# A change to a kernel

A Trainium2 kernel in Tile. Each change is traced through the code before it is run; then its result is given, and at the end why.

## The inputs

The reference program's inputs, by name, type and shape:

~~~text
x: float32 [8, 16, 256, 256]
L0_conv_weights: float32 [3, 3, 16, 8, 16]
L1_conv_base_weight: float32 [16, 16, 9, 9]
L1_conv_spline_weight: float32 [16, 16, 9, 9, 8]
L1_conv_spline_scaler: float32 [16, 16, 9, 9]
L1_conv_bias_weight: float32 [16]
L2_conv_Wq: float32 [256, 256]
L2_conv_bq: float32 [256]
L2_conv_Wk: float32 [256, 256]
L2_conv_bk: float32 [256]
L2_conv_Wv: float32 [256, 256]
L2_conv_bv: float32 [256]
L3_conv_weight: float32 [16, 16, 3, 3]
~~~

## The kernel

This version passes the check below. Parts that the changes do not touch are left out, as marked.

~~~python
import heapq
from contextlib import ExitStack
import numpy as np
import concourse.bass as bass
import concourse.tile as tile
from concourse import mybir
from concourse._compat import with_exitstack
F32 = mybir.dt.float32
AF = mybir.ActivationFunctionType
ALU = mybir.AluOpType
AX = mybir.AxisListType
PSUM = bass.MemoryType.PSUM
DRAM = bass.MemoryType.DRAM
B, C, H, W = 8, 16, 256, 256
P = 128
WP = W + 2
# ... lines 17 to 23 stand in the diff
    hi, lo = p // 16, p % 16
    fold = np.stack([h * 16 + lo[:, None] == np.arange(32)[None, :] for h in range(2)], 1)
    unfold = np.zeros((4, 2, C, 2, 4, P), np.float32)
    for h in range(2):
        for k in range(4):
            unfold[k, h, :, h, k] = np.arange(C)[:, None] == lo[None, :]
    sel = np.stack([16 * g + 8 * h + hi[:, None] == np.arange(32)[None, :] for g in range(2) for h in range(2)], 1)
    spread = np.zeros((4, 2, 2, 8, 2, 2, 8, C), np.float32)
# ... lines 32 to 35 left out
    diff = np.zeros((B, C, C, B), np.float32)
    for i in range(C):
        for a in range(B - 1):
            diff[a, i, i, a] = 1.0
            diff[B - 1, i, i, a] = -1.0
        diff[:, i, i, B - 1] = 1.0 / B
    parts = {
        "pair": 0.5 * (p[:, None] // 2 == p[None, :] // 2),
        "diff": diff.reshape(P, P),
        "fold": fold.reshape(P, 2 * 32),
        "unfold": unfold.reshape(P, 8 * P),
        "sel": sel.reshape(P, 4 * 32),
        "spread": spread.reshape(P, 4 * P),
# ... lines 49 to 61 left out
    at = 0
    cols = []
    for name, a in parts.items():
        a = np.asarray(a, np.float32)
        _CONST[name] = (at, a.shape[1])
        at += a.shape[1]
        cols.append(a)
    return np.ascontiguousarray(np.concatenate(cols, 1))
def _padding():
    z = 1.5 - np.arange(P) % 4
    d = np.abs(np.abs(z) - 2)
# ... lines 73 to 83 stand in the diff
    step = np.float32(-(np.log(10000.0) / n))
    div = np.exp(np.arange(0, n, 2, dtype=np.float32) * step).astype(np.float32)
    ang = (pos * div).astype(np.float32)
    emb = np.zeros((C * n, n), np.float32)
    emb[:, 0::2] = np.sin(ang)
    emb[:, 1::2] = np.cos(ang)
    emb = emb.reshape(C, 2, P, 2, 8, 16)
    return np.ascontiguousarray(emb.transpose(2, 1, 0, 4, 3, 5)).reshape(P, 2, C, n)
def _layout(w0, bw, sw, sc, bias, wq, bq, wk, bk, wv, bv, w3):
    w0 = w0.reshape(3, 3, C, P)
    l0 = np.zeros((2, 2, 4, C, 2, P), np.float32)
# ... lines 95 to 99 left out
    l0 = l0.reshape(2, P, 2 * P).transpose(1, 0, 2)
    sw = sw.transpose(1, 4, 2, 3, 0).reshape(C, 2, 4, 81 * C).transpose(0, 2, 1, 3).reshape(64, 2 * 81 * C)
    sw = np.concatenate([sw, sw])
    sc = np.broadcast_to(sc.transpose(1, 2, 3, 0).reshape(1, C, 1, 81 * C), (2, C, 4, 81 * C)).reshape(P, 81 * C)
    bt = bw.transpose(1, 2, 3, 0).reshape(C, 9, 3, 3, C)
    main = np.zeros((4, C, 9, 3, 2, C), np.float32)
    for ro in range(2):
        for dh in range(3):
            main[ro + dh, :, :, :, ro] = bt[:, :, dh]
    main = np.tile(main.reshape(64, 9 * 96), (2, 1))
    b1 = np.tile(bias, 8).reshape(P, 1)
    qk = np.concatenate([wq.T, wk.T], 1).reshape(2, P, 512).transpose(1, 0, 2)
# ... lines 112 to 123 stand in the diff
    def __init__(self, kind, make):
        self.kind, self.make, self.tile, self.left = kind, make, None, 0
    def __call__(self):
        if self.tile is None:
            self.tile = self.make()
        return self.tile
TIMES = [
    -169.18, -34.09, -135.29, -133.06, -176.05, -184.62, -127.56, -65.38, -81.36, -72.21, -68.03, -394.02,
# ... lines 132 to 141 left out
class _Op:
    __slots__ = ("engine", "us", "run", "lag", "mode", "bufs", "after", "left", "rank")
class _Order:
# ... lines 145 to 148 left out
    def op(self, engine, us, run, reads, writes, lag=0.0, mode=None):
        o = _Op()
        o.engine, o.us, o.run, o.lag, o.mode = engine, us, run, lag, mode
        o.after = []
        before = {}
# ... lines 154 to 156 left out
        for k in writes:
            if k in self.wrote:
                before[self.wrote[k]] = 1
            before.update(dict.fromkeys(self.read.get(k, ())))
        before.pop(o, None)
        for k in reads:
            self.read.setdefault(k, []).append(o)
# ... lines 164 to 166 left out
        for b in before:
            b.after.append(o)
        o.left = len(before)
        o.bufs = list(dict.fromkeys(k[0] for k in [*reads, *writes] if isinstance(k[0], _Buf)))
        for b in o.bufs:
            b.left += 1
        return o
    def run(self, sets):
        ready = []
        for n, ops in enumerate(sets):
            for m, o in enumerate(reversed(ops), 1):
                at = n * self.period + self.times[-m] if n else -1000.0 - m
                o.rank = (at, n, -m)
                if not o.left:
                    heapq.heappush(ready, (o.rank, o))
        while ready:
            held = []
            while True:
                rank, o = heapq.heappop(ready)
                take = {}
                for b in o.bufs:
                    if b.tile is None:
                        take[b.kind] = take.get(b.kind, 0) + 1
                if all(self.free[kind] >= n for kind, n in take.items()):
                    break
                held.append((rank, o))
            for h in held:
                heapq.heappush(ready, h)
            for b in o.bufs:
                if b.tile is None:
# ... lines 197 to 199 left out
            for b in o.bufs:
                b.left -= 1
                self.free[b.kind] += not b.left
            for a in o.after:
# ... lines 204 to 206 left out
class _Net:
    def __init__(self, ctx, tc, d, out):
        self.tc, self.nc, self.d, self.out = tc, tc.nc, d, out
        self.const = ctx.enter_context(tc.tile_pool(name="const", bufs=1))
        self.dram = ctx.enter_context(tc.tile_pool(name="scratch", bufs=1, space=DRAM))
        nc = self.nc
        nc.scalar.preload_act_table_set("natural_log_exp_and_others")
        self.k = {}
        self.constants(self.const, "pair", "diff")
        self.d0 = self.dram.tile([(H + 2) * P * WP + 16], F32, name="d0")
# ... lines 217 to 223 stand in the diff
        at = _CONST[names[0]][0]
        n = sum(_CONST[name][1] for name in names)
        ct = pool.tile([P, n], F32, name=f"ct_{first}")
        self.nc.sync.dma_start(out=ct, in_=self.d["consts"][:, at : at + n])
        for name in names:
            a, w = _CONST[name]
            self.k[name] = ct[:, a - at : a - at + w]
    def rstd(self, pool, var, name):
# ... lines 232 to 234 left out
        nc.vector.tensor_scalar(v, var, EPS, None, ALU.add)
# ... lines 236 to 241 left out
        nc.vector.tensor_scalar(t, t, -0.5, 1.5, ALU.mult, ALU.add)
        nc.vector.tensor_tensor(r, r, t, ALU.mult)
        return r
    def combine(self, pool, psum, avg, mean, var, name):
        nc = self.nc
        n = mean.shape[1]
        ps = psum.tile([P, n], F32, name=f"{name}_pm", tag="gn")
        nc.tensor.matmul(ps, avg, mean, start=True, stop=True)
        m = pool.tile([P, n], F32, name=f"{name}_m")
        nc.vector.tensor_copy(m, ps)
# ... lines 252 to 254 left out
        nc.vector.tensor_tensor(e, e, var, ALU.add)
        ps2 = psum.tile([P, n], F32, name=f"{name}_pv", tag="gn")
        nc.tensor.matmul(ps2, avg, e, start=True, stop=True)
        return m, self.rstd(pool, ps2, name)
    def by_channel(self, pool, psum, m, r, name, sel="same_lo"):
# ... lines 260 to 263 left out
        ps = psum.tile([P, 2, 8], F32, name=f"{name}_pb_{sel}", tag="gn")
        nc.tensor.matmul(ps, self.k[sel], dg, start=True, stop=True)
        out = self.const.tile([P, 2, 8], F32, name=f"{name}_bc_{sel}")
        nc.vector.tensor_copy(out, ps)
        return out
    def stats_bc(self, st, name, sels=("same_lo",)):
        nc, tc = self.nc, self.tc
        pool = self.const
        with tc.tile_pool(name=f"{name}_ps", bufs=1, space=PSUM) as psum:
            mv = pool.tile([P, 2], F32, name=f"{name}_mv")
            nc.vector.bn_aggr(mv, st.rearrange("p n s -> p (n s)"))
            m, r = self.combine(pool, psum, self.k["pair"], mv[:, 0:1], mv[:, 1:2], name)
            return [self.by_channel(pool, psum, m, r, name, sel) for sel in sels]
    def stats0(self):
# ... lines 278 to 280 left out
        with tc.tile_pool(name="s0", bufs=3) as pool, tc.tile_pool(name="s0s", bufs=1) as one:
            st = one.tile([P, n * 8, 6], F32, name="st0")
            for i in range(n):
                t = pool.tile([P, cols], F32, name="xs")
                nc.sync.dma_start(out=t, in_=x[:, i * cols : (i + 1) * cols])
                for j in range(8):
                    nc.vector.bn_stats(st[:, i * 8 + j, :], t[:, j * 512 : (j + 1) * 512])
            with tc.tile_pool(name="g0_ps", bufs=1, space=PSUM) as psum:
                mv = one.tile([P, 2], F32, name="g0_mv")
                nc.vector.bn_aggr(mv, st.rearrange("p n s -> p (n s)"))
                m, r = self.combine(one, psum, self.k["pair"], mv[:, 0:1], mv[:, 1:2], "g0")
                wd = self.const.tile([P, P], F32, name="wd")
                nc.vector.tensor_scalar(wd, self.k["diff"], r, None, ALU.mult)
                pb = psum.tile([P, 1], F32, name="g0_pb", tag="gn")
# ... lines 295 to 298 left out
    def layer0(self, wd, bd, tiles=range(TILES)):
        nc, tc = self.nc, self.tc
        xf = self.d["x"].rearrange("b c h w -> (b c) (h w)")
        last = B - 1
        with ExitStack() as st:
            one = st.enter_context(tc.tile_pool(name="l0_one", bufs=1))
            self.constants(one, "fold", "ident")
            sbuf = st.enter_context(tc.tile_pool(name="l0_sb", bufs=2))
            psum = st.enter_context(tc.tile_pool(name="l0_ps", bufs=1, space=PSUM))
# ... lines 308 to 311 left out
            stats = self.const.tile([P, 2 * TILES, 6], F32, name="st1")
# ... lines 313 to 317 left out
            ROW = P * WP
            ring = []
            for i in range(2):
                t = one.tile([P, 4, WP], F32, name=f"dn{i}")
                nc.vector.memset(t, 0.0)
                ring.append(t)
            for row in (0, H + 1):
                nc.sync.dma_start(
                    out=self.d0[row * ROW : row * ROW + ROW].rearrange("(p w) -> p w", p=P), in_=ring[0][:, 0, :]
                )
                nc.sync.dma_start(
                    out=self.x1[row and 15, :, :, row and 9, row and 1, :].rearrange("b c w -> (b c) w"),
                    in_=ring[0][:, 0, 0:W],
                )
                nc.sync.dma_start(
                    out=self.x1p[:, row and 1, :, row and H // 2, :], in_=ring[0][:, 0, 0:W]
                )
            nc.sync.dma_start(out=self.d0[(H + 2) * ROW :].unsqueeze(0), in_=ring[0][0:1, 0, 0:16])
            places = dict(io=1, kt=2, v=6, sq=2, f=2, ls=2, e=2, rs=2, s=3, pr=2, dd=4)
            banks = dict(x=3, u=2)
            order = _Order({**places, **banks}, 61.05, TIMES)
            def buf(kind, shape, name=None):
                pool = psum if kind in banks else sbuf
                n = {**places, **banks}[kind]
                return _Buf(kind, lambda: pool.tile(shape, F32, name=name or kind, tag=kind, bufs=n))
            def prepare(i, op):
                xs = buf("io", [P, 2, 512], "xs")
                t = ring[i % 2]
                def fetch():
                    nc.sync.dma_start(
                        out=xs().rearrange("p h x -> p (h x)"), in_=xf[:, i * 1024 : i * 1024 + 1024]
                    )
                op("SP", 0.5, fetch, [], [(xs, 0)], lag=6.0)
                ps = buf("x", [P, 2, 512], "pd")
                def products():
                    for h in range(2):
                        nc.tensor.matmul(ps()[:, h], wd, xs()[:, h], start=True, stop=True)
                def move():
                    nc.scalar.activation(
                        t[:, :, 1 : 1 + W], ps().rearrange("p h (r w) -> p (h r) w", w=W), AF.Identity, bias=bd
                    )
                op("PE", 1.75, products, [(xs, 0)], [(ps, 0)], mode="full")
                op("ACT", 1.1, move, [(ps, 0)], [("ring", i % 2)])
                def put():
                    at = (1 + 4 * i) * ROW
                    nc.scalar.dma_start(
                        out=self.d0[at : at + 4 * ROW].rearrange("(r p w) -> p r w", r=4, p=P), in_=t
                    )
                op("ACT", 0.1, put, [("ring", i % 2)], [("d0", i)], lag=8.0)
            def work(i):
                ops = []
                def op(*a, **k):
                    ops.append(order.op(*a, **k))
                if i + 2 < TILES:
                    prepare(i + 2, op)
                kt = [buf("kt", [P, 8 * WP]) for _ in range(2)]
                for h in range(2):
                    for dx in range(2):
                        def fetch(h=h, dx=dx):
                            at = (4 * i + 2 * h) * ROW + dx
                            nc.sync.dma_start(
                                out=kt[h]()[dx * 64 : dx * 64 + 64],
                                in_=self.d0[at : at + 4 * ROW].rearrange("(p f) -> p f", f=8 * WP),
                            )
                        op("SP", 0.5, fetch, [("d0", i), ("d0", i + 2 * h - 1)], [(kt[h], dx)], lag=6.0)
                res = buf("io", [P, 2, 512], "res")
                v = [buf("v", [P, 8, 512]) for _ in range(2)]
                def votes(h, j, g):
                    ps = buf("x", [P, 2, 512], "cv")
                    def products():
                        t = kt[h]().rearrange("p (a w) -> p a w", a=8)
                        for n in range(2):
                            a = 4 * g + 2 * n
                            nc.tensor.matmul(ps()[:, n], w[:, 0, j, :], t[:, a : a + 2, 0:W], start=True, stop=False)
                        for n in range(2):
                            a = 4 * g + 2 * n
                            at = slice(n * 64, n * 64 + 64)
                            nc.tensor.matmul(
                                ps()[:, n], w[at, 1, j, :], t[at, a : a + 2, 2 - n : 2 - n + W], start=False, stop=True
                            )
                    def move():
                        nc.scalar.copy(
                            v[h]()[:, 4 * g : 4 * g + 4, j * W : j * W + W],
                            ps().rearrange("p n (a w) -> p (n a) w", w=W),
                        )
                    op("PE", 3.2, products, [(kt[h], 0), (kt[h], 1)], [(ps, 0), (v[h], "turn")], mode="votes")
                    op("ACT", 1.1, move, [(ps, 0)], [(v[h], g, j)])
# ... lines 405 to 410 left out
                def rows(ap):
                    return ap.rearrange("p (r w) -> p r w", w=W)
                def squash(s, read):
                    n2 = buf("u", [P, P], "n2")
                    f = buf("f", [P, 4, P])
                    for h in range(2):
                        sq = buf("sq", [P, 512])
                        def square(h=h, sq=sq):
                            nc.scalar.activation(rows(sq()), s(h), AF.Square)
                        def add(h=h, sq=sq):
# ... lines 421 to 444 left out
                def factor(f, h, also=()):
                    fb = buf("x", [P, 2, 512], "fb")
                    def products():
                        for b in also:
                            b()
                        for n in range(2):
                            for j in range(2):
                                at = slice(64 * j, 64 * j + 64)
                                nc.tensor.matmul(
                                    fb()[:, j, n * P : n * P + P],
                                    unfold[at, h, 2 * j + n, :],
                                    f()[at, 3],
                                    start=True,
                                    stop=True,
                                )
                    op("PE", 0.6, products, [(f, 3)], [(fb, 0)] + [(b, "taken") for b in also], mode="r64")
                    return fb
                def logits(s, read, f, before):
                    pl = buf("u", [P, 512], "pl")
                    for h in range(2):
# ... lines 465 to 468 left out
                        for g in range(2):
# ... lines 470 to 478 left out
                            def add(h=h, g=g, n=n, pr=pr):
                                for t in range(n):
                                    at = 32 * (0, 2, 1, 3)[t]
# ... lines 482 to 543 left out
                def weighted(rs):
                    s = buf("s", [P, 2, 2, W])
                    for h in range(2):
                        def term(images, h=h):
                            rb = [buf("x", [P, 2, 512], "rb") for _ in images]
                            def products():
                                for pair, r in zip(images, rb):
                                    for n, a in enumerate(pair):
                                        g, j = a // 4, (0, 2, 1, 3)[a % 4]
                                        at = slice(32 * j, 32 * j + 32)
                                        nc.tensor.matmul(
                                            r()[:, n], spread[at, g, h, :], rs()[at], start=True, stop=True
                                        )
# ... lines 557 to 568 left out
                        def add(out, a, b, us):
# ... lines 570 to 602 left out
                for h in range(2):
# ... lines 604 to 606 left out
                    def add(h=h):
# ... lines 608 to 630 left out
            first = []
# ... lines 632 to 636 left out
    def layer1(self, bc, bc4, images=range(B), strips=range(16)):
        nc, tc = self.nc, self.tc
        with ExitStack() as st:
            one = st.enter_context(tc.tile_pool(name="l1_one", bufs=1))
# ... lines 641 to 643 left out
            psum = st.enter_context(tc.tile_pool(name="l1_ps", bufs=1, space=PSUM))
# ... lines 645 to 671 left out
            stats = one.tile([P, 8, 16, 6], F32, name="st2")
            bases_ps = [psum.tile([P, 2, W], F32, name=f"ps1_{i}") for i in range(2)]
            bufs = dict(xr=3, d=3, a=3, e=3, res=4, rs=4, y=2, sq=3)
            def make(kind, shape):
                return (psum if kind == "sq" else sbuf).tile(shape, F32, name=f"{kind}1", tag=kind, bufs=bufs[kind])
            images, strips = list(images), list(strips)
            todo = [(b, j) for b in images for j in strips]
            assert len(strips) % 2 == 0
            xrs, raws, ress, parts, to_square = {}, {}, {}, {}, {}
            rows = lambda ap: ap.rearrange("p (m w) -> p m w", w=W)
# ... lines 682 to 707 left out
            def groups(n):
# ... lines 709 to 725 left out
            def square(n):
                if to_square[n]:
                    part, q, scale = to_square[n].pop(0)
# ... lines 729 to 742 left out
            def right(n):
                b, j = todo[n]
                t = ring[n % 3]
                for (p, m), part in zip(groups(n), parts.pop(n)):
# ... lines 747 to 749 left out
                    if end is not None:
                        for kind in range(2):
                            row = t[:, kind, p, 1 : 1 + W]
# ... lines 753 to 756 left out
            def silu(n):
                b, j = todo[n]
                for k, raw in enumerate(raws.pop(n)):
# ... lines 760 to 763 left out
                    if j == 15 * k:
                        row = s[:, k, 1 : 1 + W]
# ... lines 766 to 771 left out
            def products(i, kind, q):
                j = todo[i][1]
                cur = ring[i % 3]
                both = cur[:, kind, 0:8].rearrange("p (k m) w -> p k m w", k=2)
                for dx in range(3):
                    lhs = tw[:, kind, q, dx].rearrange("p r o -> p (r o)")
                    cols = slice(dx, dx + W)
                    start = not (q or kind or dx or i % 2)
                    stop = bool(i % 2 and q and kind and dx == 2)
                    for n in range(4):
                        if n + q < 4:
                            mm(i, n, None, lhs, both[:, :, n + q, cols], start, stop)
                        else:
                            mm(i, n, 0, lhs, cur[:, kind, 4, cols], stop=stop)
                            last = cur[:, kind, 8] if j == 15 else ring[(i + 1) % 3][:, kind, 0]
                            mm(i, n, 1, lhs, last[:, cols], stop=stop)
            def silu_products(i):
                for dx in range(3):
                    for n in range(4):
                        for k in (i, i + 1):
                            half = n // 2 ^ k % 2
                            at = slice(64 * half, 64 * half + 64)
                            src = sring[k % 2 * 2 + n % 2]
                            mm(
                                k, n, None, wm[at, dx], src[at, :, dx : dx + W], bool(k % 2 and not dx), dx == 2 and not k % 2
                            )
            def evict(n):
                b, j = todo[n]
                ps, res = bases_ps[n % 2], ress.pop(n)
                y = make("y", [P, 16, 2, 16])
                for k in range(2):
                    nc.vector.scalar_tensor_tensor(
                        y[:, :, k],
                        ps[:, k].rearrange("p (n j) -> p n j", j=16),
                        b1,
                        res[:, k].rearrange("p (n j) -> p n j", j=16),
                        ALU.add,
                        ALU.add,
                    )
                nc.vector.bn_stats(stats[:, b, j, :], y.rearrange("p n k j -> p (n k j)"))
# ... lines 812 to 815 left out
                if j == 15:
                    nc.vector.bn_aggr(self.mv2[:, :, b], stats[:, b].rearrange("p n s -> p (n s)"))
            def edges(i):
                for kind in range(2):
                    for col in (0, WP - 1):
# ... lines 821 to 824 left out
            N = len(todo)
            with tc.manual_schedule():
                at1, at2 = (ring[i].rearrange("p k m w -> p (k m w)") for i in (1, 2))
                sw, sc, main = at2[:, :2592], at2[:, 2592:3888], at1[:, :864]
                ws = one.tile([P, 2, 3, 3, C], F32, name="ws")
                wf = ws.rearrange("p k h w o -> p (k h w o)")
# ... lines 831 to 843 left out
                for k in range(2):
                    part = sw[:, k * 1296 : k * 1296 + 1296]
                    (nc.vector, nc.gpsimd)[k].tensor_tensor(part, part, sc, ALU.mult)
                ps, pm = (t.rearrange("p k w -> p (k w)") for t in bases_ps)
                for k in range(2):
                    for m in range(9):
                        nc.tensor.matmul(
                            ps[:, k * 144 : k * 144 + 144],
# ... lines 852 to 860 left out
                for n in range(N + 3):
                    if n < N:
                        cubes(n)
                    if n == 0:
                        nc.vector.tensor_copy(wf, ps[:, :288])
# ... lines 866 to 868 left out
                        for k in range(2):
                            for q in range(2):
                                for h in range(2):
                                    for ro in range(2):
                                        dh = 2 * q + h - ro
                                        if 0 <= dh < 3:
                                            lanes = slice(64 * h, 64 * h + 64)
                                            nc.vector.tensor_copy(tw[lanes, k, q, :, ro, :], ws[lanes, k, dh])
# ... lines 877 to 892 left out
                    steps = self.ahead1(n, N, images, bases_ps)
                    if 1 <= n <= N:
                        for kind, q in ((0, 0), (1, 0), (0, 1), (1, 1)):
                            if (kind, q) == (1, 1) and steps and steps[0][0] == "PE":
                                steps.pop(0)[2]()
                            products(n - 1, kind, q)
                        for step in steps:
                            step[2]()
# ... lines 901 to 905 left out
    def ahead1(self, n, N, images, ps):
# ... lines 907 to 911 left out
        if 0 <= k < 8 and N > 32:
            self.patch(images[0], k % 2, k // 2 * 4, 4)
        if k == 0:
            at = iter([ps[(n + m) % 2].rearrange("p k w -> p (k w)") for m in (0, 1, 4)])
            self.bc2, self.steps = self.stats2_steps(self.small, "g2a", lambda: lambda t=next(at): t)
        slots = ((0, 2), (2, 4), (4, 5), (5, 7), (7, 9))
        return self.steps[slice(*slots[k])] if 0 <= k < len(slots) else []
    def norm_steps(self, pool, name, bank, avg, mean, var):
        nc = self.nc
        n = mean.shape[1]
        m, e, v, r, t = (pool.tile([P, n], F32, name=f"{name}_{k}") for k in "mevrt")
        p, q = bank(), bank()
        def center():
# ... lines 925 to 927 left out
            nc.vector.tensor_tensor(e, e, var, ALU.add)
# ... lines 929 to 931 left out
        def polish():
            nc.vector.tensor_tensor(t, r, r, ALU.mult)
            nc.vector.tensor_tensor(t, t, v, ALU.mult)
            nc.vector.tensor_scalar(t, t, -0.5, 1.5, ALU.mult, ALU.add)
            nc.vector.tensor_tensor(r, r, t, ALU.mult)
        return (m, r), [
            ("PE", 0.6, lambda: nc.tensor.matmul(p()[:, :n], avg, mean, start=True, stop=True), [p]),
            ("DVE", 0.8, center, [p]),
            ("PE", 0.6, lambda: nc.tensor.matmul(q()[:, :n], avg, e, start=True, stop=True), [q]),
            ("DVE", 0.2, lambda: nc.vector.tensor_scalar(v, q()[:, :n], EPS, None, ALU.add), [q]),
# ... lines 942 to 944 left out
    def stats2_steps(self, pool, name, bank):
# ... lines 946 to 951 left out
        def turn():
            for i, t in enumerate((m, r)):
# ... lines 954 to 959 left out
        return out, steps + [
            ("DVE", 0.6, turn, []),
            (
                "PE",
# ... lines 964 to 971 left out
    def stats3_steps(self, pool, name, bank):
        nc = self.nc
        mv = self.st3[1]
        e, own, dg, out, nm, bias = (
            pool.tile([P, n], F32, name=f"{name}_{k}")
            for k, n in dict(e3=P, own=2, dg=16, bc=16, nm=8, bias=8).items()
# ... lines 978 to 981 left out
        def about():
            nc.vector.tensor_tensor(e, mv[:, 0], p()[:, :P], ALU.subtract)
            nc.vector.tensor_tensor(e, e, e, ALU.mult)
            nc.vector.tensor_tensor(e, e, mv[:, 1], ALU.add)
        def columns():
            for i, a in enumerate((mv[:, 0], e)):
                nc.tensor.matmul(q()[:, i : i + 1], a, self.k["mean"][:, 0:1], start=True, stop=True)
        def turn():
            nc.vector.tensor_scalar(dg[:, 0], self.k["hi8"], m, None, ALU.mult)
            nc.vector.tensor_scalar(dg[:, 1], self.k["hi8"], r, None, ALU.mult)
        def shift():
            nc.vector.tensor_copy(out, u()[:, :16].rearrange("p (i b) -> p i b", i=2))
            nc.vector.tensor_tensor(nm, out[:, 0], out[:, 1], ALU.mult)
# ... lines 995 to 1002 stand in the diff
            ("PE", 1.2, columns, [q]),
            ("DVE", 0.2, lambda: nc.vector.tensor_copy(own, q()[:, :2]), [q]),
            *steps,
            ("DVE", 0.5, turn, []),
            (
                "PE",
                0.6,
# ... lines 1010 to 1015 left out
            ("PE", 1.1, sums, [z]),
            ("DVE", 0.2, lambda: nc.vector.tensor_copy(bias, z()[:, :8]), [z]),
        ]
    def early2(self, pool):
        self.w2 = {
            name: pool.tile(shape, F32, name=f"w2_{name}")
            for name, shape in dict(qk=[P, 2, 512], v=[P, 2, 256], bqk=[P, 512], b2v=[P, 2]).items()
        }
        self.pt = [pool.tile([P, 2, C, 8, 32], F32, name="pt0")]
        self.emb0 = pool.tile([P, 2, 256], F32, name="emb0")
        self.mv2 = pool.tile([P, 2, 8], F32, name="mv2")
        self.nc.vector.memset(self.mv2, 0.0)
        self.small = pool
# ... lines 1029 to 1035 stand in the diff
        self.nc.sync.dma_start(
            out=self.pt[b % 2][:, half, c : c + n].rearrange("p c r f -> p (c r) f"),
            in_=self.x2[b][c : c + n, :, 8 * half : 8 * half + 8].rearrange("c r h n k j -> (h n) (c r) (k j)"),
        )
    def layer2(self, images=range(B), channels=range(C)):
        nc, tc = self.nc, self.tc
        images = list(images)
        with ExitStack() as st:
            self.tpool = st.enter_context(tc.tile_pool(name="l2_t", bufs=2))
            one = st.enter_context(tc.tile_pool(name="l2_one", bufs=1))
            load = st.enter_context(tc.tile_pool(name="l2_load", bufs=2))
            mid = st.enter_context(tc.tile_pool(name="l2_mid", bufs=2))
            wqk, wv, bqk, bv = (self.w2[name] for name in ("qk", "v", "bqk", "b2v"))
            self.pt.append(one.tile([P, 2, C, 8, 32], F32, name="pt1"))
            emb = one.tile([P, 2, C, 256], F32, name="emb")
            first = load.tile([P, 8, 16, 2, 16], F32, name="res2")
            nc.sync.dma_start(out=emb[:, :, 1:4], in_=self.d["emb"][:, :, 1:4])
            nc.sync.dma_start(
                out=first.rearrange("p c n k j -> p c (n k j)"),
                in_=self.x2[images[0]][0:8].rearrange("c r h n k j -> (r h) c (n k j)"),
            )
            nc.sync.dma_start(out=emb[:, :, 4:C], in_=self.d["emb"][:, :, 4:C])
            psum = st.enter_context(tc.tile_pool(name="l2_ps", bufs=2, space=PSUM))
            stats = self.st3
            def bank():
                t = []
                def get():
                    if not t:
                        t.append(psum.tile([P, 512], F32, name="pb2", tag="po"))
                    return t[0]
                return get
            def patches(b):
                pt = self.pt[b % 2]
                for half in range(2):
                    self.patch(b, half, 0, C)
                return pt
            def rows(b, c):
                res = load.tile([P, 8, 16, 2, 16], F32, name="res2")
                nc.sync.dma_start(
                    out=res.rearrange("p c n k j -> p c (n k j)"),
# ... lines 1076 to 1084 stand in the diff
                    after = images[n + 1] if n + 1 < len(images) else None
# ... lines 1086 to 1093 stand in the diff
                            ress[after, 0] = rows(after, 0)
                        if c == 2 and n == 1:
                            last, steps = self.stats2_steps(self.small, "g2b", bank)
                            for _, _, run, _ in steps:
                                run()
                        if c == 0 and after is None:
                            self.bc3 = self.stats3(bank, "g3a")
                        if c == 6 and after is None:
                            self.first3(images[0])
# ... lines 1103 to 1115 stand in the diff
            run()
        return out
    def attend(self, mid, psum, b, c, pt, res, emb, wqk, wv, bqk, bv, bc, stats):
        nc = self.nc
        t = self.tpool.tile([P, 2, 8, 32], F32, name="t")
        nc.vector.tensor_scalar(
            t, pt[:, :, c], bc[:, 0, b, c : c + 1], bc[:, 1, b, c : c + 1], ALU.subtract, ALU.mult
        )
        t = t.rearrange("p h r f -> p h (r f)")
        nc.gpsimd.tensor_tensor(t, t, emb, ALU.add)
        qk = mid.tile([P, 2, 512], F32, name="qk")
        for k in range(2):
            ps = psum.tile([P, 512], F32, name="pqk")
            for n in range(2):
                nc.tensor.matmul(ps, t[:, n, k * P : (k + 1) * P], wqk[:, n, :], start=n == 0, stop=n == 1)
            nc.vector.tensor_tensor(qk[:, k, :], ps, bqk, ALU.add)
        pv = psum.tile([P, 2, 256], F32, name="pv")
        vt = mid.tile([P, 2, 2, 8, 2, 8], F32, name="vt")
# ... lines 1134 to 1136 left out
        for k in range(2):
            src = pv[:, k].rearrange("p (r i o s) -> p o s i r", r=8, i=2, o=2)
            for o in range(2):
                nc.scalar.activation(vt[:, k, o], src[:, o], AF.Identity, bias=bv[:, k : k + 1])
        ps = psum.tile([P, 2, 256], F32, name="psc")
        for k in range(2):
            for n in range(2):
                nc.tensor.matmul(
                    ps[:, k],
                    qk[:, n, 256 + k * P : 256 + (k + 1) * P],
                    qk[:, n, 0:256],
                    start=n == 0,
                    stop=n == 1,
                )
        a = mid.tile([P, 2, 256], F32, name="a")
        nc.scalar.activation(a, ps, AF.Sigmoid, scale=1.0 / 16.0)
        po = psum.tile([P, 2, 256], F32, name="po")
        for o in range(2):
            for k in range(2):
# ... lines 1156 to 1275 stand in the diff
    st = net.layer0(*net.stats0())
    late = ctx.enter_context(tc.tile_pool(name="late", bufs=1))
    net.constants(late, "ident", "ident3")
    net.early2(ctx.enter_context(tc.tile_pool(name="l2_early", bufs=1)))
    net.layer1(*net.stats_bc(st, "g1", ("same_lo", "same_c4")))
    net.early3(ctx.enter_context(tc.tile_pool(name="l3_early", bufs=1)))
    net.layer2()
# ... lines 1283 to 1318 left out
def kernel(**inputs):
# ... lines 1320 to 1326 left out
    out = nc.dram_tensor("out_0_dram", (B, C, H, W), F32, kind="ExternalOutput").ap()
# ... lines 1328 to 1331 left out
~~~

## The check

Each version is built for the chip and then run in the instruction-level simulator with its race detector on. The run must end, and the outputs must be finite and agree with the reference within bounds. A version can fail by a data race, a semaphore race, a deadlock, NaN or inf, wrong values, a read of memory that it has not written, or a refusal by the build. The simulator fills memory that was never written with NaN and refuses most reads of bytes that still belong to an earlier tile. Tile gives a tile its slot at its first write; tiles of one tag take their slots in the order in which the code first writes them, while other ready work may be reordered; a deadlock over slots is found when the kernel is built. The race detector takes semaphore waits and drains, with what follows from them, as order. Queue order serves between TensorE's matmuls and transposes, except in the row-tile case below; on another engine it does not order a compute instruction's write after an earlier compute instruction's read, whatever the distance. It also counts as data races, when nothing orders them, two engines on one PSUM bank and 32-partition quadrant, reads included; two matmuls from different row tiles of one tiling mode into one bank and quadrant; and two Pool instructions in which different Q7 cores both read or both write the same 16 partitions, the cores being counted from each operand's start partition. A wait on an engine's compute instruction covers its earlier compute instructions. Most reads of SBUF or PSUM bytes last written under another tensor's name are refused, padding included.

## Change 1, to the kernel above

~~~diff
--- before.py
+++ after.py
@@ -17,7 +17,6 @@
 GRID_H = 0.4
 EPS = 1e-5
 TILES = H // 4
-R3 = 6
 _CONST = {}
 def _consts():
     p = np.arange(P)
@@ -73,11 +72,11 @@
     v = np.maximum(2 - d, 0) ** 3 - 4 * np.maximum(1 - d, 0) ** 3
     return np.stack([v, v * (z > 0)], 1)
 def _ident3():
-    a = np.zeros((R3 + 2, C, 3, R3 // 2, C, 2), np.float32)
+    a = np.zeros((4, 2, C, 3, 2, C, 2), np.float32)
     for c in range(C):
-        for r in range(R3):
-            a[r + 1, c, 1, r // 2, c, r % 2] = 1.0
-    return a.reshape(P, 3 * C * R3)
+        for ro in range(2):
+            a[:, 1 - ro, c, 1, ro, c, ro] = 1.0
+    return a.reshape(P, 3 * 2 * 32)
 def _embedding():
     n = 256
     pos = np.arange(C * n, dtype=np.float32)[:, None]
@@ -112,12 +111,15 @@
     v = wv.T.reshape(2, P, 256).transpose(1, 0, 2)
     bqk = np.broadcast_to(np.concatenate([bq, bk]), (P, 512))
     b2v = bv.reshape(2, P).T
-    l3 = np.zeros((R3 + 2, C, 3, R3 // 2, C, 2), np.float32)
-    for dh in range(3):
-        for dw in range(3):
-            for ro in range(R3):
-                l3[ro + dh, :, dw, ro // 2, :, ro % 2] = w3[:, :, 2 - dh, 2 - dw].T
-    l3 = l3.reshape(P, 3 * C * R3)
+    l3 = np.zeros((4, 2, C, 3, 2, C, 2), np.float32)
+    for q in range(2):
+        for r in range(2):
+            for ro in range(2):
+                dh = 2 * q + r - ro
+                if 0 <= dh < 3:
+                    for dw in range(3):
+                        l3[:, r, :, dw, q, :, ro] = w3[:, :, 2 - dh, 2 - dw].T
+    l3 = l3.reshape(P, 3 * 2 * 32)
     made = dict(l0=l0, sw=sw, sc=sc, main=main, b1=b1, qk=qk, v=v, bqk=bqk, b2v=b2v, l3=l3)
     return {k: np.ascontiguousarray(a, np.float32) for k, a in made.items()}
 class _Buf:
@@ -217,7 +219,7 @@
         self.x1 = self.dram.tile([16, B, C, 10, 2, W], F32, name="x1")
         self.x1p = self.dram.tile([B, 2, C, H // 2 + 1, W], F32, name="x1p")
         self.x2 = [self.dram.tile([C, 8, 16, 16, 2, 16], F32, name=f"x2_{b}") for b in range(B)]
-        self.x3 = [self.dram.tile([H + 4, C, W], F32, name=f"x3_{b}") for b in range(B)]
+        self.x3 = [self.dram.tile([8, C, 16, 2, WP], F32, name=f"x3_{b}") for b in range(B)]
     def constants(self, pool, first, last=None):
         names = list(_CONST)
         names = names[names.index(first) : names.index(last or first) + 1]
@@ -995,8 +997,11 @@
             nc.vector.tensor_scalar(nm, nm, -1.0, None, ALU.mult)
         def sums():
             for q in range(4):
-                for dw in range(3):
-                    nc.tensor.matmul(z()[32 * q : 32 * q + 32, :8], self.w3[:, dw, 0], nm, start=dw == 0, stop=dw == 2)
+                at = slice(32 * q, 32 * q + 32)
+                for k in range(6):
+                    nc.tensor.matmul(
+                        z()[at, :8], self.w3[at, k // 2, k % 2], nm[at], start=k == 0, stop=k == 5
+                    )
         return (out, bias), [
             ("PE", 0.8, lambda: nc.tensor.matmul(p()[:, :P], self.k["mean"], mv[:, 0], start=True, stop=True), [p]),
             ("DVE", 0.9, about, [p]),
@@ -1029,7 +1034,7 @@
     def early3(self, pool):
         self.st3 = pool.tile([P, P, 6], F32, name="st3"), pool.tile([P, 2, P], F32, name="mv3")
         self.nc.vector.memset(self.st3[1], 0.0)
-        self.w3 = pool.tile([P, 3, R3 // 2, 32], F32, name="w3")
+        self.w3 = pool.tile([P, 3, 2, 32], F32, name="w3")
         self.nc.sync.dma_start(out=self.w3.rearrange("p d t m -> p (d t m)"), in_=self.d["l3"])
         self.small = pool
     def patch(self, b, half, c, n):
@@ -1076,9 +1081,6 @@
                     in_=self.x2[b][c : c + 8].rearrange("c r h n k j -> (r h) c (n k j)"),
                 )
                 return res
-            def wrap(b):
-                nc.sync.dma_start(out=self.x3[b][0:1], in_=self.x3[b][H : H + 1])
-                nc.sync.dma_start(out=self.x3[b][H + 1 : H + 4], in_=self.x3[b][1:4])
             pts, ress = {images[0]: self.pt[images[0] % 2]}, {(images[0], 0): first}
             with tc.manual_schedule(engines={mybir.EngineType.SP}):
                 for n, b in enumerate(images):
@@ -1086,8 +1088,6 @@
                     for c in channels:
                         if c == 1:
                             ress[b, 1] = rows(b, 8)
-                        if c == 2 and n:
-                            wrap(images[n - 1])
                         if c == 3 and after is not None:
                             pts[after] = patches(after)
                         if c == 9 and after is not None:
@@ -1103,13 +1103,10 @@
                         bc = self.bc2 if after is not None else last
                         e = self.emb0 if c == 0 else emb[:, :, c]
                         self.attend(mid, psum, b, c, pts[b], ress[b, c // 8], e, wqk, wv, bqk, bv, bc, stats)
-                self.wrap = lambda: wrap(images[-1])
     def first3(self, b):
-        self.x3s = {}
-        at = self.pt[0].rearrange("p h c r f -> p (h c r f)")
-        for i, n in enumerate((R3 // 2, 0)):
-            xs = at[:, i * 4096 : i * 4096 + 11 * WP].rearrange("p (g w) -> p g w", w=WP)
-            self.x3s[n] = self.fetch3(b, n, xs)
+        xs = self.pt[0].rearrange("p h c r f -> p (h c r f)")[:, : 24 * WP].rearrange("p (g w) -> p g w", w=WP)
+        self.fetch3(b, 0, 24, xs)
+        self.x3s = xs
     def stats3(self, bank, name):
         out, steps = self.stats3_steps(self.small, name, bank)
         for _, _, run, _ in steps:
@@ -1156,120 +1153,129 @@
                 nc.tensor.matmul(
                     po[:, o], vt[:, k, o].rearrange("p s i r -> p (s i r)"), a[:, k, :], start=k == 0, stop=k == 1
                 )
-        y = mid.tile([P, 2, 16, 16], F32, name="y2", bufs=3)
+        y = mid.tile([P, 2, WP], F32, name="y2", bufs=3)
+        rows = y[:, :, 1 : 1 + W]
         nc.vector.tensor_tensor(
-            y,
+            rows.rearrange("p o (n j) -> p o n j", j=16),
             po.rearrange("p o (n j) -> p o n j", j=16),
             res[:, c % 8].rearrange("p n k j -> p k n j"),
             ALU.add,
         )
-        y = y.rearrange("p o n j -> p o (n j)")
         i = b * C + c
-        nc.vector.bn_stats(stats[0][:, i, :], y.rearrange("p o w -> p (o w)"))
+        nc.vector.bn_stats(stats[0][:, i, :], rows)
         nc.vector.bn_aggr(stats[1][:, :, i], stats[0][:, i])
-        rows = self.x3[b][1 : 1 + H, c].rearrange("(h k r) w -> k r h w", k=2, r=8)
-        for k in range(2):
-            nc.sync.dma_start(out=rows[k], in_=y[:, k])
-    def fetch3(self, b, n, xs):
-        nc = self.nc
-        G = 11
-        g0, k = n * G, min(G, -(-H // R3) - n * G)
-        at = self.x3[b][g0 * R3, 0]
-        nc.sync.dma_start(
-            out=xs[:, :k, 1 : 1 + W],
-            in_=bass.AP(tensor=at.tensor, offset=at.offset, ap=[[W, P], [R3 * C * W, k], [1, W]]),
-        )
-        nc.gpsimd.tensor_copy(xs[:, :k, 0:1], xs[:, :k, W : W + 1])
-        nc.gpsimd.tensor_copy(xs[:, :k, WP - 1 : WP], xs[:, :k, 1:2])
-        return xs
+        nc.gpsimd.tensor_copy(y[:, :, 0:1], y[:, :, W : W + 1])
+        nc.gpsimd.tensor_copy(y[:, :, WP - 1 : WP], y[:, :, 1:2])
+        nc.sync.dma_start(out=self.x3[b][:, c].rearrange("r h k w -> r h (k w)"), in_=y.rearrange("p k w -> p (k w)"))
+    def fetch3(self, b, g, n, xs):
+        rows = self.x3[b].rearrange("r c h k w -> (r c) (h k w)")
+        at = xs.rearrange("p g w -> p (g w)")
+        for k in range(g, g + n, 8):
+            m = min(8, g + n - k)
+            if k < 32:
+                self.nc.sync.dma_start(
+                    out=at[:, (k - g) * WP : (k - g + m) * WP], in_=rows[:, k * WP : (k + m) * WP]
+                )
+            else:
+                self.nc.sync.dma_start(out=at[0:32, (k - g) * WP : (k - g + 1) * WP], in_=rows[0:32, 0:WP])
     def layer3(self, images=range(B)):
         nc, tc = self.nc, self.tc
-        groups, G, T = -(-H // R3), 11, R3 // 2
         with ExitStack() as st:
-            io = st.enter_context(tc.tile_pool(name="l3_io", bufs=4))
-            psum = st.enter_context(tc.tile_pool(name="l3_ps", bufs=6, space=PSUM))
-            w = self.w3
+            io = st.enter_context(tc.tile_pool(name="l3_io", bufs=2))
+            psum = st.enter_context(tc.tile_pool(name="l3_ps", bufs=2, space=PSUM))
             stat = dict.fromkeys(images, self.bc3)
             def bank():
                 t = []
                 def get():
                     if not t:
-                        t.append(psum.tile([P, 512], F32, name="p3b", tag="p3b", bufs=1))
-                    return t[0]
+                        t.append(psum.tile([P, 4, 512], F32, name="p3"))
+                    return t[0][:, 0]
                 return get
-            def fetch(b, n):
-                return self.fetch3(b, n, io.tile([P, G, WP], F32, name="x3s", bufs=8))
+            def fetch(b):
+                xs = io.tile([P, 33, WP], F32, name="x3s", bufs=3)
+                self.fetch3(b, 0, 33, xs)
+                return lambda k, g: xs[32 * k : 32 * k + 32, g : g + 2]
             def weights(b):
-                ws = io.tile([P, 3, T, 32], F32, name="ws3", bufs=2)
+                ws = io.tile([P, 3, 2, 32], F32, name="ws3")
                 nc.vector.scalar_tensor_tensor(
                     ws.rearrange("p d t m -> p (d t m)"),
-                    w.rearrange("p d t m -> p (d t m)"),
+                    self.w3.rearrange("p d t m -> p (d t m)"),
                     stat[b][0][:, 1, b : b + 1],
                     self.k["ident3"],
                     ALU.mult,
                     ALU.add,
                 )
                 return ws
-            def step(b, s, ws, xs):
-                work = [(t, s, xs[s]) for t in range(T)] + [(s, T, xs[T])]
-                n = [min(G, -(-(H - 2 * t) // R3) - q * G) for t, q, _ in work]
-                y = io.tile([P, G, W], F32, name="y3", bufs=3)
-                for g in range(0, max(n), 2):
-                    ps = psum.tile([P, 2, W], F32, name="p3s")
-                    size = [min(2, k - g) for k in n]
-                    for dw in range(3):
-                        for q, (t, _, x) in enumerate(work):
-                            if size[q] > 0:
-                                nc.tensor.matmul(
-                                    ps[32 * q : 32 * q + 32, : size[q]],
-                                    ws[:, dw, t],
-                                    x[:, g : g + size[q], dw : dw + W],
-                                    start=dw == 0,
-                                    stop=dw == 2,
-                                    skip_group_check=True,
-                                )
-                    if todo:
-                        todo.pop(0)[2]()
-                    for parts, k in self.alike(size):
-                        if k > 0:
-                            nc.vector.tensor_scalar(
-                                y[parts, g : g + k], ps[parts, :k], stat[b][1][parts, b : b + 1], None, ALU.add
+            def products(s, q, ws, xs, ps):
+                for dw in range(3):
+                    for j in range(4):
+                        k = (j + q) % 4
+                        for c in range(4):
+                            g = 8 * s + 2 * c + (j + q) // 4
+                            nc.tensor.matmul(
+                                ps[32 * c : 32 * c + 32, j].rearrange("p (g w) -> p g w", w=W),
+                                ws[32 * k : 32 * k + 32, dw, q],
+                                xs(k, g)[:, :, dw : dw + W],
+                                start=q == 0 and dw == 0,
+                                stop=q == 1 and dw == 2,
+                                skip_group_check=True,
                             )
-                for q, (t, quarter, _) in enumerate(work):
-                    yq = y[32 * q : 32 * q + 32].rearrange("(o r) g w -> r o g w", r=2)
-                    for r in range(2):
-                        at = self.out[b, 0, quarter * G * R3 + 2 * t + r]
-                        nc.scalar.dma_start(
-                            out=bass.AP(
-                                tensor=at.tensor, offset=at.offset, ap=[[H * W, C], [R3 * W, n[q]], [1, W]]
-                            ),
-                            in_=yq[r, :, : n[q]],
-                        )
+            def finish(b, s, ps):
+                y = io.tile([P, 2, 4, W], F32, name="y3", bufs=3)
+                bias = stat[b][1][:, b : b + 1]
+                src = ps.rearrange("p j (g w) -> p g j w", w=W)
+                nc.scalar.activation(y[:, :, 0:2], src[:, :, 0:2], AF.Identity, bias=bias)
+                nc.vector.tensor_scalar(y[:, :, 2:4], src[:, :, 2:4], bias, None, ALU.add)
+                for c in range(4):
+                    for ro in range(2):
+                        row = 64 * s + 16 * c + 1 + ro
+                        n = 8 if row + 14 < H else 7
+                        yc = y[32 * c : 32 * c + 32].rearrange("(o r) g j w -> r o (g j) w", r=2)[ro]
+                        for first, m, at in ((0, n, row),) if n == 8 else ((0, 7, row), (7, 1, 0)):
+                            to = self.out[b, 0, at]
+                            (nc.scalar if c % 2 else nc.sync).dma_start(
+                                out=bass.AP(tensor=to.tensor, offset=to.offset, ap=[[H * W, C], [2 * W, m], [1, W]]),
+                                in_=yc[:, first : first + m],
+                            )
             images = list(images)
-            order = (T, 0, 1, 2)
-            xs = {(images[0], n): self.x3s.get(n) or fetch(images[0], n) for n in order}
-            self.wrap()
+            rest = io.tile([P, 9, WP], F32, name="x3r", bufs=1)
+            self.fetch3(images[0], 24, 9, rest)
+            edge = io.tile([P, 3, WP], F32, name="x3e", bufs=1)
+            nc.sync.dma_start(
+                out=edge, in_=self.x3[images[0]].rearrange("r c h k w -> (r c) (h k) w")[:, 23:26]
+            )
+            def first(k, g):
+                part = slice(32 * k, 32 * k + 32)
+                if g + 2 <= 24:
+                    return self.x3s[part, g : g + 2]
+                return edge[part, g - 23 : g - 21] if g == 23 else rest[part, g - 24 : g - 22]
+            seen = io.tile([P, 4], F32, name="seen", bufs=1)
+            xs = {images[0]: first}
             ws = weights(images[0])
             stat[images[-1]], todo = self.stats3_steps(self.small, "g3b", bank)
             with tc.manual_schedule():
-                for b, after in zip(images, [*images[1:], None]):
-                    for s in range(T):
-                        if after is not None:
-                            for n in order[: s + 2] if s == 0 else order[s + 1 : s + 2]:
-                                xs[after, n] = fetch(after, n)
-                        if s == 2 and after is not None:
-                            ws_after = weights(after)
-                        step(b, s, ws, {n: xs[b, n] for n in order})
-                    if after is not None:
+                for b in images[1:3]:
+                    xs[b] = fetch(b)
+                for n, b in enumerate(images):
+                    for s in (0, 2):
+                        ps = [psum.tile([P, 4, 512], F32, name="p3") for _ in range(2)]
+                        for q in range(2):
+                            for k in range(2):
+                                products(s + k, q, ws, xs[b], ps[k])
+                                if q:
+                                    finish(b, s + k, ps[k])
+                                else:
+                                    nc.scalar.copy(seen, ps[k][:, :, 0])
+                        if todo:
+                            todo.pop(0)[2]()
+                        while todo and todo[0][0] != "PE":
+                            todo.pop(0)[2]()
+                        if s == 0 and n + 1 < len(images):
+                            if n and n + 2 < len(images):
+                                xs[images[n + 2]] = fetch(images[n + 2])
+                            ws_after = weights(images[n + 1])
+                    if n + 1 < len(images):
                         ws = ws_after
-    @staticmethod
-    def alike(sizes):
-        out, at = [], 0
-        for n in range(1, len(sizes) + 1):
-            if n == len(sizes) or sizes[n] != sizes[at]:
-                out.append((slice(32 * at, 32 * n), sizes[at]))
-                at = n
-        return out
 @with_exitstack
 def net_kernel(ctx: ExitStack, tc: tile.TileContext, d: dict, out: bass.AP):
     net = _Net(ctx, tc, d, out)
~~~

### Trace

1. Hunks in order.
- `R3` is removed.
- `ident3` and `l3` become [128, 3·2·32]: partitions (4 blocks, r, channel), columns (dw, q, out channel, ro).
- `x3[b]` becomes [8, 16, 16, 2, 258].
- `sums` runs six 32×32-tile matmuls per quadrant of `z`.
- `w3` becomes [128, 3, 2, 32].
- `wrap` and its calls are removed.
- `first3` loads 24 padded row groups into `pt[0]`.
- `attend`: `y2` is 258 wide, `bn_stats` reads a strided view, two Pool copies fill the pads, one store.
- `fetch3` loads in blocks of 8 groups.
- `layer3`: PSUM tag `p3` of 4 banks × 2; SBUF tags `x3s` (3), `ws3` (2), `y3` (3), `x3r`, `x3e`, `seen`.

2. Layout of `x3`. The old store `(h k r) w -> k r h w` shows that partition (r h), half k holds image row 16h + 8k + r. The new store writes `x3[b][:, c]` as `r h (k w)`, 128 runs of 516 values. `fetch3` views it as `(r c) (h k w)`, so partition (r c), group g holds row 8g + r, and block k of 32 partitions holds r = 2k, 2k+1. Store and load agree.

3. Pads. The DVE add writes columns 1..256. The first Pool copy writes column 0 from column 256, the second column 257 from column 1. All 258 columns are written under the name `y2` before the store reads them. Both copies are SBUF only and start at partition 0 over 128 partitions, so each Q7 core keeps its own 16 partitions. The column wrap that left `fetch3` now travels with the stored rows.

4. `bn_stats` on `rows`. The operand is [128, 2, 256] with a step of 258, the same 512 values as before, and the later dims stay inside the partition's row. Whether the instruction accepts two free dims for one group of 6 results, the Trainium skill does not say. This stays an open build risk, not a shown fault.

5. Which groups are read? `g = 8s + 2c + (j + q) // 4`, and `xs(k, g)` covers g and g+1. The carry is 1 only for j = 3, q = 1, where k = 0. First trip: s = 0, c = 0 reads groups 0, 1. Last trip: s = 3, c = 3 with carry reads 31, 32 on partitions 0..31. `fetch3(b, 0, 33)` runs k = 0, 8, 16, 24, then k = 32 writes `at[0:32]` from group 0. That replaces the removed row wrap. Partitions 32..127 of group 32 stay unwritten, and only k = 0 reaches that group.

6. Image 0. `first3` takes 24·258 = 6192 of the 8192 values of `pt[0]`; image 7 uses `pt[1]`. In `first`, g ≤ 22 reads `x3s`. g = 23 (s = 2, c = 3, carry) reads `edge[0:2]`, groups 23 and 24. g = 24..31 reads `rest[g-24 : g-22]`, at most `7:9`. `fetch3(.., 24, 9)` writes slots 0..7 fully and slot 8 on partitions 0..31, matching k = 0.

7. Values. Bank j, quadrant c, half g', column (o, ro) goes to row 64s + 16c + 8g' + 2j + 1 + ro, which is `row` plus `(g j)` steps of 2W. Its inputs are rows 8g + 2(j+q) + r, an offset of 2q + r − ro from the row above the output, equal to `dh`. The centre tap dh = 1 is (q = 0, r = 1) for ro = 0 and (q = 1, r = 0) for ro = 1, which `a[:, 1 - ro, c, 1, ro, c, ro]` encodes. At s = 3, c = 3: ro = 0 gives 241..255; ro = 1 gives 242 + 14 = 256, so seven rows go out and the eighth goes to row 0. Rows 1..255 and 0 are each written once.

8. `sums`. Quadrant q of `z` adds `w3[at, dw, q']` against `nm[at]` over three dw and two q'; with r inside the contraction each ro collects all three dh. The channel is still partition mod 16. Row tile q writes only quadrant q, so no two row tiles share a bank and quadrant.

9. Accumulation bits. Each bank × quadrant holds one group of 512 columns. The Trainium skill, "PSUM — Partial Sum Buffer", states that a first matmul clears bits only in its bank and the quadrants it writes, so `start` at q = 0, dw = 0 for quadrant c leaves the other groups intact. The same page allows a synchronised read in the middle of a group.

10. Do two row tiles meet in one bank? At q = 0 bank j is written by row tile j, at q = 1 by row tile (j+1) mod 4, in the same quadrants. Queue order does not serve there. Between them stands `nc.scalar.copy(seen, ps[k][:, :, 0])`, which reads all four banks on all 128 partitions. It waits for the q = 0 matmuls of that tile, and the q = 1 matmuls overwrite what it reads, so they wait for it. Column 0 of every bank is written at q = 0, so the read is of written bytes. The chain PE → ACT → PE orders the two row tiles.

11. Slot reuse in PSUM. The next `p3` tile writes row tile j after row tile j+1 of the earlier one, but it gets the slot only at release, after the readers in `finish`, which waited for PE. In `finish`, ACT reads banks 0, 1 and DVE banks 2, 3, so no bank has two engines. Two tiles of 4 banks fill the 8 banks exactly, the layer 2 pool being closed.

12. Deadlock over slots? Each trip writes `ps[0]`, `ps[1]`, finishes both, then pops one PE step and all non-PE steps behind it, so a `bank()` tile is read out before the next pair is written. Some steps are left out; six banks appear (p, q, the two of `norm_steps`, u, z), so `todo` empties by about n = 2, well before `weights(7)` at n = 6. `x3s`: images 1, 2 at the start, 3 at n = 1 in the third slot, 4 at n = 2 in image 1's slot, up to 7 at n = 5 in image 4's. Every slot's readers precede its refill. `ws3`: weights n+1 reuses the slot of n−1.

13. SBUF. `l3_io` holds 3·34056 + 3·8192 + 2·768 + 9288 + 3096 + 16 = 140680 bytes, about 14 KB above the old pool. The printed resident pools add roughly 55 KB, about 196 KB against about 208 KiB (212992). The `late` constants are left out, so the total cannot be completed; the printed margin is near 17 KB.

14. Weighing. Indices, wrap, weights, written bytes and slots all close on printed lines. The riskiest new access is the q = 1 matmul into a bank and quadrant last written by another row tile, closed by `nc.scalar.copy(seen, ps[k][:, :, 0])`. What remains possible is a build refusal of the strided `bn_stats` operand or of space, neither shown by the code. The version is expected to pass.

Verdict before the run: it passes the check (chance of passing: 62 in 100).

### Result

The version passed the check. It also gave the right result on a Trainium2 chip.

## Why change 1 passed

A near version failed with a data race:

~~~text
PsumBankConflict: PSUM bank conflict (core 0): PE WRITE(p3_43410) and the earlier PE WRITE(p3_43410) both use PSUM bank 0, partitions 0-31, and nothing orders them: the earlier instruction is PE instruction #20455 and engine PE is only synchronized with PE instructions through #20422. PSUM collision: two Tensor Engine matmuls from different row tiles (stationary operands at SBUF partitions 0 and 32, tiling mode 32x32) write the same PSUM bank quadrant (partitions 0-31 and 0-31) without ordering. The PE array runs different row tiles of one tiling mode concurrently; on trn2 this is NRT error 1004 (PSUM_COLLISION) at 4 or more fp32 columns per matmul and silently wrong sums at 1-2 columns.
[cut]
~~~

From that version to this one (the hunks that bear on the fault; 3 others are left out):

~~~diff
--- before.py
+++ after.py
@@ -1214,5 +1214,5 @@
                             g = 8 * s + 2 * c + (j + q) // 4
                             nc.tensor.matmul(
-                                ps[j][32 * c : 32 * c + 32].rearrange("p (g w) -> p g w", w=W),
+                                ps[32 * c : 32 * c + 32, j].rearrange("p (g w) -> p g w", w=W),
                                 ws[32 * k : 32 * k + 32, dw, q],
                                 xs(k, g)[:, :, dw : dw + W],
@@ -1253,4 +1250,5 @@
                     return self.x3s[part, g : g + 2]
                 return edge[part, g - 23 : g - 21] if g == 23 else rest[part, g - 24 : g - 22]
+            seen = io.tile([P, 4], F32, name="seen", bufs=1)
             xs = {images[0]: first}
             ws = weights(images[0])
@@ -1261,5 +1259,5 @@
                 for n, b in enumerate(images):
                     for s in (0, 2):
-                        ps = [[psum.tile([P, 512], F32, name="p3") for _ in range(4)] for _ in range(2)]
+                        ps = [psum.tile([P, 4, 512], F32, name="p3") for _ in range(2)]
                         for q in range(2):
                             for k in range(2):
@@ -1267,4 +1265,6 @@
                                 if q:
                                     finish(b, s + k, ps[k])
+                                else:
+                                    nc.scalar.copy(seen, ps[k][:, :, 0])
                         if todo:
                             todo.pop(0)[2]()
~~~

The weak place is `products`. With `k = (j + q) % 4`, bank j is written by row tile j at q = 0 and by row tile (j+1) mod 4 at q = 1, in the same four quadrants. The Trainium skill, "PSUM — Partial Sum Buffer", states the rule: different row tiles must not use one bank at the same time, and software has to order them. The message repeats it.

The order comes from `nc.scalar.copy(seen, ps[k][:, :, 0])`. It reads column 0 of all four banks on all 128 partitions, so it waits for the q = 0 matmuls, and the q = 1 matmuls wait for it.

The near version lacked this copy and `seen`. Its message names two PE writes to `p3_43410`, bank 0, partitions 0-31, with stationary operands at partitions 0 and 32. That fits j = 0, c = 0 at q = 0 and q = 1. The ids agree: #20455 minus #20422 is 33, and the last q = 0 write to bank 0, quadrant 0 (dw = 2) is the 33rd matmul of its group of 48, which fits if #20422 is the last PE instruction before that group and each matmul counts as one instruction. The message gives no id for the later write.

The single four-bank tile lets one copy cover every bank.

The trace in hindsight. The forecast was right. Step 10 decided it: it found the change of row tile between q = 0 and q = 1 and closed it with the `seen` copy, the line that the near version lacked. The 140680 bytes of step 13 and the 6192 values of step 6 hold. The result settles the two open doubts: the build accepted the strided `bn_stats` operand of step 4, and SBUF space sufficed. Step 12 rested on left-out step lists for when `todo` empties, and step 13 on a rough 55 KB without the `late` constants.

To carry over. Where an accumulation group in one PSUM bank and quadrant changes the start partition of its stationary operand between matmuls of one tiling mode, look for a wait or an explicit drain between the two row tiles, and where the wait comes through another engine's access, check that this access covers every bank and quadrant involved.
